# A change to a kernel

A Trainium2 kernel in Tile for eight cores. Each change is traced through the code before it is run; then its result is given, and at the end why.

## The inputs

From the reference program:

~~~python
kernel_name = 'mk_adj_preln_d2_adj_512_86c548'
def setup_float32(seed: int = 0):
    np.random.seed(seed)
    _w = jnp.asarray
    def _rec_inputs():
        import jax
        import jax.numpy as jnp
        _gk = jax.random.key(0)
        x = -0.0003929 + 0.9999 * jax.random.normal(jax.random.fold_in(_gk, 1), (32, 512, 512), jnp.float32)
        _w = (1.0 + jnp.arange(512, dtype=jnp.float32)) ** -0.5
        _w = _w / _w.mean()
        _pij = jnp.clip(0.0078125 * _w[:, None] * _w[None, :], 0.0, 1.0)
        _a = jax.random.uniform(jax.random.fold_in(_gk, 2), (512, 512)) < _pij
        _a = jnp.logical_or(_a, jnp.eye(512, dtype=bool))
        _af = _a.astype(jnp.float32)
        _af = _af * jax.random.uniform(jax.random.fold_in(_gk, 3), (512, 512), jnp.float32, 0.05, 1)
        adj = _af
        return x, adj
    x, adj = _rec_inputs()
    def _L0_gnn_setup():
        import jax, jax.numpy as jnp
        import numpy as np
        B, N, D, O = (8, 4096, 512, 512)
        key = jax.random.key(0)
        k1, k2, k3, k4 = jax.random.split(key, 4)
        x = jax.random.normal(k1, (B, N, D), dtype=jnp.float32)
        adj = jax.random.uniform(k2, (N, N), dtype=jnp.float32)
        weight = jax.random.normal(k3, (D, O), dtype=jnp.float32) * 0.02
        bias = jax.random.normal(k4, (O,), dtype=jnp.float32) * 0.02
        return {'x': x, 'adj': adj, 'weight': weight, 'bias': bias}
    _L0_gnn_all = _L0_gnn_setup()
    _L0_gnn_in = {k: v for k, v in _L0_gnn_all.items() if k in ('weight', 'bias', )}
    del _L0_gnn_all
    def _L1_gnn_setup():
        import jax, jax.numpy as jnp
        import numpy as np
        B, N, D, H = (4, 2048, 512, 8)
        HD = D // H
        key = jax.random.key(0)
        ks = jax.random.split(key, 10)
        x = jax.random.normal(ks[0], (B, N, D), dtype=jnp.float32)
        adj = (jax.random.uniform(ks[1], (N, N)) < 0.1).astype(jnp.float32)
        s = 1.0 / np.sqrt(D)
        Wq = jax.random.normal(ks[2], (D, D), dtype=jnp.float32) * s
        Wk = jax.random.normal(ks[3], (D, D), dtype=jnp.float32) * s
        Wv = jax.random.normal(ks[4], (D, D), dtype=jnp.float32) * s
        Wo = jax.random.normal(ks[5], (D, D), dtype=jnp.float32) * s
        bq = jnp.zeros((D,), jnp.float32)
        bk = jnp.zeros((D,), jnp.float32)
        bv = jnp.zeros((D,), jnp.float32)
        bo = jnp.zeros((D,), jnp.float32)
        return {'x': x, 'adj': adj, 'Wq': Wq, 'bq': bq, 'Wk': Wk, 'bk': bk, 'Wv': Wv, 'bv': bv, 'Wo': Wo, 'bo': bo}
    _L1_gnn_all = _L1_gnn_setup()
    _L1_gnn_in = {k: v for k, v in _L1_gnn_all.items() if k in ('Wq', 'bq', 'Wk', 'bk', 'Wv', 'bv', 'Wo', 'bo', )}
    del _L1_gnn_all
    return {
        "x": x,
        "adj": adj,
        "L0_gnn_weight": _L0_gnn_in["weight"],
        "L0_gnn_bias": _L0_gnn_in["bias"],
        "L1_gnn_Wq": _L1_gnn_in["Wq"],
        "L1_gnn_bq": _L1_gnn_in["bq"],
        "L1_gnn_Wk": _L1_gnn_in["Wk"],
        "L1_gnn_bk": _L1_gnn_in["bk"],
        "L1_gnn_Wv": _L1_gnn_in["Wv"],
        "L1_gnn_bv": _L1_gnn_in["bv"],
        "L1_gnn_Wo": _L1_gnn_in["Wo"],
        "L1_gnn_bo": _L1_gnn_in["bo"],
    }
def setup_inputs():
    return {k: jnp.asarray(v).astype(jnp.bfloat16) for k, v in setup_float32(0).items()}
~~~

## The kernel

This version passes the check below.

~~~python
from concourse import mybir
from concourse.masks import make_identity
from concourse.libnrt import PhysicalAddress, get_dma_mask_from_physical, logical_to_physical_core_id
FP32 = mybir.dt.float32
BF16 = mybir.dt.bfloat16
ACT = mybir.ActivationFunctionType
ALU = mybir.AluOpType
AX = mybir.AxisListType
P = 128
T = 4
N = 512
H = 8
HD = 64
NB = 4
EPS = 1e-5
def input_shard_spec():
    return {"x": (("core_a", "core_b", "hbm"), None, None)}
def kernel(tc, ins, outs):
    from contextlib import ExitStack
    nc = tc.nc
    x, adj, out = ins["x"], ins["adj"], outs[0]
    with ExitStack() as stack:
        pool = lambda name, bufs, **k: stack.enter_context(tc.tile_pool(name=name, bufs=bufs, **k))
        const = pool("const", 1)
        one = pool("one", 1)
        work = pool("work", 2)
        small = pool("small", 3)
        ppool = pool("pp", 12)
        xpool = pool("xx", 3)
        psS = stack.enter_context(tc.psum_pool(name="psS", bufs=2))
        psM = stack.enter_context(tc.psum_pool(name="psM", bufs=3))
        psO = stack.enter_context(tc.psum_pool(name="psO", bufs=1))
        xs = [const.tile([P, T, N], BF16, name=f"xt{b}") for b in range(NB)]
        x_v = [x[b, :, :].rearrange("(t p) d -> p t d", p=P) for b in range(NB)]
        adj_n = const.tile([P, T, N], BF16, name="adj_n")
        adj_v = adj[:, :].rearrange("(t p) m -> p t m", p=P)
        W = {}
        def load_w(k, eng):
            w = const.tile([P, T, N], BF16, name="w_" + k)
            eng.dma_start(out=w[:], in_=ins[k][:, :].rearrange("(t p) o -> p t o", p=P))
            W[k] = w
        x_tile = lambda t, eng: eng.dma_start(out=xs[0][:, t, :], in_=x_v[0][:, t, :])
        x_tile(0, nc.sync)
        x_tile(2, nc.scalar)
        x_tile(1, nc.sync)
        x_tile(3, nc.scalar)
        nc.sync.dma_start(out=adj_n[:, 0:2, :], in_=adj_v[:, 0:2, :])
        nc.scalar.dma_start(out=adj_n[:, 2:4, :], in_=adj_v[:, 2:4, :])
        b0 = const.tile([P, N], BF16, name="b0")
        load_w("L0_gnn_weight", nc.sync)
        nc.scalar.dma_start(out=b0[:], in_=ins["L0_gnn_bias"][:].partition_broadcast(P))
        load_w("L1_gnn_Wq", nc.sync)
        load_w("L1_gnn_Wk", nc.sync)
        load_w("L1_gnn_Wv", nc.sync)
        nc.sync.dma_start(out=xs[1][:], in_=x_v[1])
        load_w("L1_gnn_Wo", nc.sync)
        bo = const.tile([P, N], BF16, name="bo")
        nc.sync.dma_start(out=bo[:], in_=ins["L1_gnn_bo"][:].partition_broadcast(P))
        nc.sync.dma_start(out=xs[2][:], in_=x_v[2])
        nc.sync.dma_start(out=xs[3][:], in_=x_v[3])
        pid = nc.sync.partition_id()
        ident = const.tile([P, P], BF16, name="ident")
        make_identity(nc, ident[:])
        halves = const.tile([P, T], FP32, name="halves")
        nc.gpsimd.memset(halves[:], -0.5)
        bcol = const.tile([P, 3, T], BF16, name="bcol")
        for i, k in enumerate(("L1_gnn_bq", "L1_gnn_bk", "L1_gnn_bv")):
            nc.gpsimd.dma_start(out=bcol[:, i, :], in_=ins[k][:].rearrange("(t p) -> p t", p=P))
        bcf = const.tile([P, 3, T], FP32, name="bcf")
        zeros = const.tile([P, N], BF16, name="zeros")
        nc.vector.memset(zeros[:], 0.0)
        ones = const.tile([1, P], BF16, name="ones")
        nc.vector.memset(ones[:], 1.0)
        now = [0.0]
        pend = []
        seq = [0]
        def at(dt, fn):
            seq[0] += 1
            pend.append((now[0] + dt, seq[0], fn))
        def adv(dt):
            end = now[0] + dt
            while True:
                due = [e for e in pend if e[0] <= end]
                if not due:
                    break
                e = min(due, key=lambda e: e[:2])
                pend.remove(e)
                now[0] = max(now[0], e[0])
                e[2]()
            now[0] = end
        done = set()
        def need(*keys):
            for k in keys:
                while k not in done:
                    adv(0.1)
        def flush():
            while pend:
                adv(1.0)
        adjT = const.tile([P, T, N], BF16, name="adjT")
        ET = const.tile([P, T, N], BF16, name="ET")
        bo2 = const.tile([P, N], FP32, name="bo2")
        vaug = []
        for i in range(2):
            v = const.tile([P, T, H, HD + 1], BF16, name=f"vaug{i}")
            nc.gpsimd.memset(v[:, :, :, HD : HD + 1], 1.0)
            vaug.append(v)
        def transpose4(dst, src, evac):
            ps = psM.tile([P, T, P], BF16, name="mm")
            for c in range(T):
                nc.tensor.transpose(ps[:, c, :], src[:, c * P : (c + 1) * P], ident[:])
            adv(0.3)
            evac(dst, ps[:])
        def group(lhs, rhs, evac, i):
            ps = psM.tile([P, N], FP32, name="mm")
            for c in range(T):
                nc.tensor.matmul(ps[:], lhs(c, i), rhs(c), start=c == 0, stop=c == T - 1)
            adv(1.06)
            evac(i, ps)
        e_n = one.tile([P, T, N], BF16, name="e_n")
        m_n = xpool.tile([P, T, N], FP32, name="x2")
        nmxs = {}
        def mask_rows(t):
            amax = small.tile([P, 1], FP32, name="amax")
            nc.vector.tensor_reduce(out=amax[:], in_=adj_n[:, t, :], axis=AX.X, op=ALU.max)
            nc.vector.tensor_scalar(m_n[:, t, :], adj_n[:, t, :], -1.0, 1e9, ALU.add, ALU.mult)
            nmxs[t] = small.tile([P, 1], FP32, name="nmx", bufs=4)
            nc.vector.tensor_scalar(nmxs[t][:], amax[:], -1.0, -1e9, ALU.add, ALU.mult)
        def mask_exp(t):
            nc.scalar.activation(e_n[:, t, :], m_n[:, t, :], ACT.Exp, bias=nmxs[t][:])
        def mask_T(t):
            transpose4(ET[:, :, t * P : (t + 1) * P], e_n[:, t, :], nc.vector.tensor_copy)
        def make_bo2():
            bvb = const.tile([P, T, P], BF16, name="bvb")
            nc.vector.tensor_copy(bvb[:], bcol[:, 2, :].unsqueeze(2).to_broadcast([P, T, P]))
            group(
                lambda c, i: bvb[:, c, :],
                lambda c: W["L1_gnn_Wo"][:, c, :],
                lambda i, ps: nc.vector.tensor_tensor(bo2[:], ps[:], bo[:], ALU.add),
                0,
            )
        def ln_tile(src):
            st = small.tile([P, 6], FP32, name="st", bufs=8)
            mv = small.tile([P, 2], FP32, name="mv", bufs=8)
            nc.vector.bn_stats(st[:], src)
            nc.vector.bn_aggr(mv[:], st[:])
            ve = small.tile([P, 1], FP32, name="ve", bufs=8)
            nc.vector.tensor_scalar(ve[:], mv[:, 1:2], EPS, None, ALU.add)
            rs = small.tile([P, 1], FP32, name="rs", bufs=8)
            nc.gpsimd.tensor_tensor(rs[:], ve[:], halves[:, 0:1], ALU.pow)
            return mv, rs
        hs, xbs, yTs, hns, hTs, qs, ks, ys, oTs = ({} for _ in range(9))
        def tile_of(d, b, name, pool=None):
            if b not in d:
                d[b] = (pool or one).tile([P, T, N], BF16, name=name)
            return d[b]
        def ln1(b, t):
            xt = xs[b]
            h = tile_of(hs, b, "h", work)
            mv, rs = ln_tile(xt[:, t, :])
            nm = small.tile([P, 1], FP32, name="nm", bufs=8)
            def mid():
                nc.vector.scalar_tensor_tensor(nm[:], mv[:, 0:1], -1.0, rs[:], ALU.mult, ALU.mult)
            def fin():
                nc.scalar.activation(h[:, t, :], xt[:, t, :], ACT.Relu, scale=rs[:], bias=nm[:])
                done.add(("h", b, t))
            at(2.0, mid)
            at(3.4, fin)
        def add_b0(b, t):
            if t == 0:
                xbs[b] = xpool.tile([P, T, N], FP32, name="x2")
            nc.gpsimd.tensor_tensor(xbs[b][:, t, :], xs[b][:, t, :], b0[:], ALU.add)
        def add_bo2(b, t):
            nc.gpsimd.tensor_tensor(xbs[b][:, t, :], xbs[b][:, t, :], bo2[:], ALU.add)
        def yT_(b, i):
            yT = tile_of(yTs, b, "yT")
            need(*(("h", b, t) for t in range(T)))
            h = hs[b]
            group(lambda c, i: h[:, c, i * P : (i + 1) * P], lambda c: adjT[:, c, :], lambda i, ps: nc.scalar.copy(yT[:, i, :], ps[:]), i)
        def L0_(b, i):
            hn = tile_of(hns, b, "hn")
            xb, yT = xbs[b], yTs[b]
            def evac(i, ps):
                nc.vector.tensor_tensor(xb[:, i, :], ps[:], xb[:, i, :], ALU.add)
                mv, rs = ln_tile(xb[:, i, :])
                def fin():
                    nc.vector.tensor_scalar(hn[:, i, :], xb[:, i, :], mv[:, 0:1], rs[:], ALU.subtract, ALU.mult)
                    done.add(("hn", b, i))
                at(2.4, fin)
            group(lambda c, i: yT[:, c, i * P : (i + 1) * P], lambda c: W["L0_gnn_weight"][:, c, :], evac, i)
        def hT_(b, t):
            need(("hn", b, t))
            hT = tile_of(hTs, b, "hT")
            transpose4(hT[:, :, t * P : (t + 1) * P], hns[b][:, t, :], lambda d, s: nc.scalar.activation(d, s, ACT.Relu))
        def qk_(b, i, j, on_dve):
            z = tile_of((qs, ks)[j], b, "qT" if j == 0 else "kT", work)
            w = W["L1_gnn_Wq" if j == 0 else "L1_gnn_Wk"]
            hT = hTs[b]
            def evac(i, ps):
                if on_dve:
                    nc.vector.tensor_scalar(z[:, i, :], ps[:], bcf[:, j, i : i + 1], None, ALU.add)
                else:
                    nc.scalar.activation(z[:, i, :], ps[:], ACT.Identity, bias=bcf[:, j, i : i + 1])
            group(lambda c, i: w[:, c, i * P : (i + 1) * P], lambda c: hT[:, c, :], evac, i)
        def q_(b, i):
            qk_(b, i, 0, False)
        def k_(b, i):
            qk_(b, i, 1, False)
        def v_(b, i):
            v, hT = vaug[b % 2], hTs[b]
            group(
                lambda c, i: hT[:, c, i * P : (i + 1) * P],
                lambda c: W["L1_gnn_Wv"][:, c, :],
                lambda i, ps: nc.vector.tensor_copy(v[:, i, :, 0:HD], ps[:].rearrange("p (h d) -> p h d", h=H)),
                i,
            )
        def scores(b, s):
            hp, kt2 = s // 2, s % 2
            qT, kT = qs[b], ks[b]
            tiles = []
            for kt in (2 * kt2, 2 * kt2 + 1):
                ps = psS.tile([P, 2, N], FP32, name="S")
                for i in range(2):
                    sl = slice(i * HD, (i + 1) * HD)
                    nc.tensor.matmul(ps[:, i, :], kT[sl, hp, kt * P : (kt + 1) * P], qT[sl, hp, :], start=True, stop=True, tile_position=(i * HD, 0))
                tiles.append((kt, ps))
            adv(0.65)
            for n, (kt, ps) in enumerate(tiles):
                pe = work.tile([P, 2, N], BF16, name="pe", bufs=3)
                nc.scalar.activation(pe[:], ps[:], ACT.Exp, scale=0.125)
                pt = ppool.tile([P, 2, N], BF16, name="pt")
                pts.setdefault((b, hp), []).append(pt)
                def mult(pe=pe, pt=pt, kt=kt):
                    nc.vector.tensor_tensor(pt[:], pe[:], ET[:, kt, :].unsqueeze(1).to_broadcast([P, 2, N]), ALU.mult)
                    done.add(("p", b, hp, kt))
                at(1.2 + 0.95 * n, mult)
        def av(b, hd):
            need(*(("p", b, hd // 2, kt) for kt in range(T)))
            v, on, pt = vaug[b % 2], ons[b], pts[b, hd // 2]
            po = psO.tile([P, T, HD + 1], FP32, name="O")
            for qt in range(T):
                for kt in range(T):
                    nc.tensor.matmul(po[:, qt, :], pt[kt][:, hd % 2, qt * P : (qt + 1) * P], v[:, kt, hd, :], start=kt == 0, stop=kt == T - 1)
            adv(0.7)
            ri = small.tile([P, T, 1], FP32, name="ri")
            nc.vector.reciprocal(ri[:], po[:, :, HD : HD + 1])
            nc.vector.tensor_tensor(on[:, :, hd, :], po[:, :, 0:HD], ri[:].to_broadcast([P, T, HD]), ALU.mult)
        def av_half(b, hp, qh):
            need(*(("p", b, hp, kt, qh) for kt in range(T)))
            v, on, pt = vaug[b % 2], ons[b], pts[b, hp, qh]
            po = psO.tile([P, 2, 2, HD + 1], FP32, name="O")
            for i in range(2):
                for j in range(2):
                    for kt in range(T):
                        nc.tensor.matmul(
                            po[:, i, j, :], pt[kt // 2][:, i, kt % 2, j * P : (j + 1) * P], v[:, kt, 2 * hp + i, :], start=kt == 0, stop=kt == T - 1
                        )
            adv(0.7)
            ri = small.tile([P, 2, 2, 1], FP32, name="ri")
            nc.vector.reciprocal(ri[:], po[:, :, :, HD : HD + 1])
            nc.vector.tensor_tensor(
                on[:, 2 * qh : 2 * qh + 2, 2 * hp : 2 * hp + 2, :].rearrange("p q h d -> p h q d"),
                po[:, :, :, 0:HD],
                ri[:].to_broadcast([P, 2, 2, HD]),
                ALU.mult,
            )
        def scores_half(b, hp, qh):
            qT, kT = qs[b], ks[b]
            sets = []
            Q = N // 2
            for kt2 in range(2):
                ps = psS.tile([P, 2, 2, Q], FP32, name="S")
                for j in range(2):
                    kt = 2 * kt2 + j
                    for i in range(2):
                        sl = slice(i * HD, (i + 1) * HD)
                        nc.tensor.matmul(ps[:, i, j, :], kT[sl, hp, kt * P : (kt + 1) * P], qT[sl, hp, qh * Q : (qh + 1) * Q], start=True, stop=True, tile_position=(i * HD, 0))
                sets.append((kt2, ps))
            adv(0.65)
            for n, (kt2, ps) in enumerate(sets):
                pe = work.tile([P, 2, 2, Q], BF16, name="pe", bufs=3)
                nc.scalar.activation(pe[:], ps[:], ACT.Exp, scale=0.125)
                pt = ppool.tile([P, 2, 2, Q], BF16, name="pt")
                pts.setdefault((b, hp, qh), []).append(pt)
                def mult(pe=pe, pt=pt, kt2=kt2):
                    nc.vector.tensor_tensor(
                        pt[:], pe[:], ET[:, 2 * kt2 : 2 * kt2 + 2, qh * Q : (qh + 1) * Q].unsqueeze(1).to_broadcast([P, 2, 2, Q]), ALU.mult
                    )
                    for kt in (2 * kt2, 2 * kt2 + 1):
                        done.add(("p", b, hp, kt, qh))
                at(1.2 + 0.95 * n, mult)
        def oT_(b, t):
            oT = tile_of(oTs, b, "oT")
            transpose4(oT[:, :, t * P : (t + 1) * P], ons[b][:, t, :, :].rearrange("p h d -> p (h d)"), nc.scalar.copy)
        def Wo_(b, i):
            y = tile_of(ys, b, "y", work)
            oT, xb = oTs[b], xbs[b]
            group(
                lambda c, i: oT[:, c, i * P : (i + 1) * P],
                lambda c: W["L1_gnn_Wo"][:, c, :],
                lambda i, ps: nc.vector.tensor_tensor(y[:, i, :], ps[:], xb[:, i, :], ALU.add),
                i,
            )
        pieces = [(b, t, t + 2) for b in range(NB - 1) for t in (0, 2)] + [(NB - 1, t, t + 1) for t in range(T)]
        every = {(b, t0): nc.dram_tensor(f"every{b}_{t0}", [8, t1 - t0, P, N], BF16) for b, t0, t1 in pieces}
        phys_of = [[logical_to_physical_core_id(r, k, trn_type="TRN2") for r in range(128)] for k in range(2)]
        def send(b, t0, t1):
            y = ys[b]
            dst = every[b, t0]
            sem = cc.sems[pieces.index((b, t0, t1))]
            for arm in tc.SwitchCoreId([E.Pool], n=256):
                rank = arm.logical % 8
                target = phys_of[arm.node_id_4 & 1][arm.logical - rank]
                mask = get_dma_mask_from_physical(arm.pa.phys, target)
                if rank:
                    pa = PhysicalAddress.from_phys(target)
                    cc.remote_dma(
                        dst[rank, :, :, :].rearrange("t p d -> p t d"),
                        y[:, t0:t1, :],
                        remote_sem=sem,
                        pid=pa.pnc,
                        routing_id=pa.rid,
                        dma_engine_mask=mask,
                    )
                else:
                    cc.wait_entry_barrier(synchronizes=[])
                    total = 0
                    for k in range(1, 8):
                        total += bin(get_dma_mask_from_physical(phys_of[arm.node_id_4 & 1][arm.logical + k], target)).count("1")
                    cc.wait_inc(sem, total, acquire=[dst[:, :, :, :]])
            outv = out[:, :, :].rearrange("(r b) (t p) d -> b r t p d", b=NB, p=P)[b]
            nc.sync.dma_start(out=outv[0, t0:t1, :, :].rearrange("t p d -> p t d"), in_=y[:, t0:t1, :], cond=pid == 0)
            return dst, outv
        def store(b, t0, t1, sent):
            dst, outv = sent
            n = t1 - t0
            nc.sync.dma_start(
                out=outv[1:8, t0:t1, :, :].rearrange("r t p d -> r (t p d)"),
                in_=dst[1:8, :, :, :].rearrange("r t p d -> r (t p d)"),
                cond=pid == 0,
            )
        E = mybir.EngineType
        ons, pts = {}, {}
        n_ = lambda f, *idx: [(f, 1, i) for i in idx]
        b_ = lambda f, *idx: [(f, 0, i) for i in idx]
        p_ = lambda f, *idx: [(f, -1, i) for i in idx]
        cc = stack.enter_context(
            tc.collective(replica_groups=[list(range(8))], shared_outs=[e[:, :, :, :] for e in every.values()], sems=len(pieces))
        )
        def ship(b, t0, t1):
            sent = send(b, t0, t1)
            store(b, t0, t1, sent)
        def S_(b, i):
            scores(b, i)
        def av_(b, hd):
            av(b, hd)
        def ln1_(b, i):
            ln1(b, i)
        def x0_(b, i):
            add_b0(b, i)
        def x2_(b, i):
            add_bo2(b, i)
        def ship_(b, i):
            at(0.8, lambda: ship(b, i, i + 2))
        def bo2_(b, i):
            if b == 0:
                make_bo2()
        def window(b, plan):
            for f, d, i in plan:
                if 0 <= b + d < NB:
                    f(b + d, i)
        PLAN = (
            p_(av_, 6) + b_(v_, 0) + b_(S_, 0) + n_(x0_, 0) + b_(v_, 1, 2) + p_(av_, 7) + b_(v_, 3)
            + b_(S_, 1) + b_(bo2_, 0) + n_(x0_, 1) + b_(q_, 1) + p_(oT_, 0, 1) + b_(x2_, 0, 1) + b_(k_, 1) + p_(oT_, 2, 3)
            + b_(S_, 2) + n_(x0_, 2) + b_(av_, 0) + p_(Wo_, 0, 1) + p_(ship_, 0) + b_(q_, 2) + b_(x2_, 2, 3)
            + b_(S_, 3) + n_(x0_, 3) + b_(av_, 1) + b_(k_, 2) + n_(yT_, 0, 1)
            + b_(S_, 4) + [(ln1_, 2, 0)] + b_(av_, 2) + n_(yT_, 2, 3) + b_(q_, 3)
            + b_(S_, 5) + [(ln1_, 2, 1)] + b_(av_, 3) + b_(k_, 3) + n_(L0_, 0, 1)
            + b_(S_, 6) + [(ln1_, 2, 2)] + b_(av_, 4) + n_(L0_, 2, 3)
            + b_(S_, 7) + [(ln1_, 2, 3)] + b_(av_, 5) + n_(hT_, 0, 1) + p_(Wo_, 2) + n_(hT_, 2, 3) + p_(Wo_, 3) + p_(ship_, 2)
            + n_(q_, 0) + n_(k_, 0)
        )
        FIRST = [(ln1_, 1, i) for i in range(T)]
        def hS(b, i):
            scores_half(b, i % T, i // T)
        def avA(b, hp):
            av_half(b, hp, 0)
        def avB(b, hp):
            av_half(b, hp, 1)
        def tail_(b, i):
            at(0.8, lambda: ship(b, i, i + 1))
        LAST = (
            p_(av_, 6) + b_(v_, 0) + b_(hS, 0) + b_(x2_, 0, 1) + b_(q_, 1) + p_(av_, 7) + b_(k_, 1)
            + b_(v_, 1) + b_(hS, 1) + b_(x2_, 2, 3) + b_(v_, 2) + p_(oT_, 0, 1) + b_(v_, 3) + p_(oT_, 2, 3) + p_(Wo_, 0)
            + b_(avA, 0) + p_(Wo_, 1) + p_(ship_, 0) + b_(q_, 2) + b_(k_, 2)
            + p_(Wo_, 2) + b_(hS, 2) + b_(avA, 1) + p_(Wo_, 3) + p_(ship_, 2) + b_(q_, 3) + b_(k_, 3)
            + b_(hS, 3) + b_(avA, 2) + b_(hS, 4) + b_(avA, 3) + b_(hS, 5) + b_(oT_, 0, 1) + b_(avB, 0)
            + b_(Wo_, 0) + b_(tail_, 0) + b_(hS, 6) + b_(Wo_, 1) + b_(tail_, 1) + b_(avB, 1)
            + b_(hS, 7) + b_(avB, 2, 3) + b_(oT_, 2, 3)
            + b_(Wo_, 2) + b_(tail_, 2) + b_(Wo_, 3) + b_(tail_, 3)
        )
        def dummy(n):
            ps = psM.tile([P, N], FP32, name="mm")
            for _ in range(n):
                nc.tensor.matmul(ps[:], zeros[:, 0:P], zeros[:], start=True, stop=True)
        def startup():
            h = tile_of(hs, 0, "h", work)
            yT = tile_of(yTs, 0, "yT")
            hn = tile_of(hns, 0, "hn")
            x2 = xbs[0] = xpool.tile([P, T, N], FP32, name="x2")
            def chain(src, relu):
                st = [small.tile([P, 6], FP32, name="st", bufs=8) for _ in range(T)]
                mv = [small.tile([P, 2], FP32, name="mv", bufs=8) for _ in range(T)]
                ve = [small.tile([P, 1], FP32, name="ve", bufs=8) for _ in range(T)]
                rs = [small.tile([P, 1], FP32, name="rs", bufs=8) for _ in range(T)]
                nm = [small.tile([P, 1], FP32, name="nm", bufs=8) for _ in range(T)]
                for t in range(T + 2):
                    if t < T:
                        nc.vector.bn_stats(st[t][:], src(t))
                        nc.vector.bn_aggr(mv[t][:], st[t][:])
                        nc.vector.tensor_scalar(ve[t][:], mv[t][:, 1:2], EPS, None, ALU.add)
                        nc.gpsimd.tensor_tensor(rs[t][:], ve[t][:], halves[:, 0:1], ALU.pow)
                    u = t - 1
                    if 0 <= u < T:
                        nc.vector.scalar_tensor_tensor(nm[u][:], mv[u][:, 0:1], -1.0, rs[u][:], ALU.mult, ALU.mult)
                        relu(u, rs[u][:], nm[u][:])
            dummy(12)
            for t in range(T):
                ps = psM.tile([P, T, P], BF16, name="mm")
                for c in range(T):
                    nc.tensor.transpose(ps[:, c, :], adj_n[:, t, c * P : (c + 1) * P], ident[:])
                if t < 2:
                    nc.scalar.copy(adjT[:, :, t * P : (t + 1) * P], ps[:])
                else:
                    at(0, lambda t=t, ps=ps: nc.vector.tensor_copy(adjT[:, :, t * P : (t + 1) * P], ps[:]))
            chain(
                lambda t: xs[0][:, t, :],
                lambda t, rs, nm: nc.scalar.activation(h[:, t, :], xs[0][:, t, :], ACT.Relu, scale=rs, bias=nm),
            )
            adv(0)
            for t in range(T):
                mask_rows(t)
            pss = [psS.tile([P, 2, N], FP32, name="S") for _ in range(2)]
            for c in range(T):
                for i in range(T):
                    nc.tensor.matmul(pss[i // 2][:, i % 2, :], h[:, c, i * P : (i + 1) * P], adjT[:, c, :], start=c == 0, stop=c == T - 1)
            for i in range(T):
                (nc.vector.tensor_copy if i % 2 else nc.scalar.copy)(yT[:, i, :], pss[i // 2][:, i % 2, :])
            for t in range(T):
                mask_exp(t)
            l0 = [psM.tile([P, N], FP32, name="mm") for _ in range(2)]
            l0s = psS.tile([P, 2, N], FP32, name="S")
            l0 = [l0[0][:], l0[1][:], l0s[:, 0, :], l0s[:, 1, :]]
            for i in range(T):
                nc.tensor.matmul(l0[i], ident[:], xs[0][:, i, :], start=True, stop=False)
                nc.tensor.matmul(l0[i], ones[:], b0[0:1, :], start=False, stop=False)
                for c in range(T):
                    nc.tensor.matmul(l0[i], yT[:, c, i * P : (i + 1) * P], W["L0_gnn_weight"][:, c, :], start=False, stop=c == T - 1)
            chain(
                lambda t: l0[t],
                lambda t, rs, nm: nc.scalar.activation(hn[:, t, :], l0[t], ACT.Relu, scale=rs, bias=nm),
            )
            for t in range(T):
                done.add(("hn", 0, t))
            nc.vector.tensor_copy(bcf[:], bcol[:])
            for t in range(T):
                mask_T(t)
                nc.vector.tensor_copy(x2[:, t, :], l0[t])
                hT_(0, t)
            q_(0, 0)
            k_(0, 0)
        with tc.manual_schedule(engines={E.PE, E.DVE, E.Activation, E.Pool}):
            startup()
            for b in range(NB):
                ons[b] = work.tile([P, T, H, HD], BF16, name="on")
                if b == 0:
                    plan = list(PLAN)
                    marks = [k for k, e in enumerate(plan) if e[0] is S_][:T]
                    for t, k in reversed(list(enumerate(marks))):
                        plan.insert(k + 1, FIRST[t])
                    window(b, plan)
                else:
                    window(b, PLAN if b < NB - 1 else LAST)
            flush()
~~~

## The check

Each version is built for the chip and then run in the instruction-level simulator with its race detector on. The run must end, and the outputs must be finite and agree with the reference within bounds. A version can fail by a data race, a semaphore race, a deadlock, NaN or inf, wrong values, a read of memory that it has not written, or a refusal by the build. The simulator fills memory that was never written with NaN and refuses most reads of bytes that still belong to an earlier tile. Tile gives a tile its slot at its first write; tiles of one tag take their slots in the order in which the code first writes them, while other ready work may be reordered; a deadlock over slots is found when the kernel is built.

## Change 1, to the kernel above

~~~diff
--- before.py
+++ after.py
@@ -129,24 +129,25 @@
             nc.scalar.activation(e_n[:, t, :], m_n[:, t, :], ACT.Exp, bias=nmxs[t][:])
         def mask_T(t):
             transpose4(ET[:, :, t * P : (t + 1) * P], e_n[:, t, :], nc.vector.tensor_copy)
+        bvb = const.tile([P, T, P], BF16, name="bvb")
         def make_bo2():
-            bvb = const.tile([P, T, P], BF16, name="bvb")
-            nc.vector.tensor_copy(bvb[:], bcol[:, 2, :].unsqueeze(2).to_broadcast([P, T, P]))
             group(
                 lambda c, i: bvb[:, c, :],
                 lambda c: W["L1_gnn_Wo"][:, c, :],
                 lambda i, ps: nc.vector.tensor_tensor(bo2[:], ps[:], bo[:], ALU.add),
                 0,
             )
-        def ln_tile(src):
-            st = small.tile([P, 6], FP32, name="st", bufs=8)
-            mv = small.tile([P, 2], FP32, name="mv", bufs=8)
-            nc.vector.bn_stats(st[:], src)
-            nc.vector.bn_aggr(mv[:], st[:])
-            ve = small.tile([P, 1], FP32, name="ve", bufs=8)
-            nc.vector.tensor_scalar(ve[:], mv[:, 1:2], EPS, None, ALU.add)
-            rs = small.tile([P, 1], FP32, name="rs", bufs=8)
-            nc.gpsimd.tensor_tensor(rs[:], ve[:], halves[:, 0:1], ALU.pow)
+        def ln_pair(srcs):
+            st = small.tile([P, 2, 6], FP32, name="st", bufs=4)
+            mv = small.tile([P, 2, 2], FP32, name="mv", bufs=4)
+            ve = small.tile([P, 2], FP32, name="ve", bufs=4)
+            rs = small.tile([P, 2], FP32, name="rs", bufs=4)
+            for j in range(2):
+                nc.vector.bn_stats(st[:, j, :], srcs[j])
+            for j in range(2):
+                nc.vector.bn_aggr(mv[:, j, :], st[:, j, :])
+            nc.vector.tensor_scalar(ve[:], mv[:, :, 1], EPS, None, ALU.add)
+            nc.gpsimd.tensor_tensor(rs[:], ve[:], halves[:, 0:2], ALU.pow)
             return mv, rs
         hs, xbs, yTs, hns, hTs, qs, ks, ys, oTs = ({} for _ in range(9))
         def tile_of(d, b, name, pool=None):
@@ -156,15 +157,16 @@
         def ln1(b, t):
             xt = xs[b]
             h = tile_of(hs, b, "h", work)
-            mv, rs = ln_tile(xt[:, t, :])
-            nm = small.tile([P, 1], FP32, name="nm", bufs=8)
+            mv, rs = ln_pair([xt[:, t + j, :] for j in range(2)])
+            nm = small.tile([P, 2], FP32, name="nm", bufs=4)
             def mid():
-                nc.vector.scalar_tensor_tensor(nm[:], mv[:, 0:1], -1.0, rs[:], ALU.mult, ALU.mult)
-            def fin():
-                nc.scalar.activation(h[:, t, :], xt[:, t, :], ACT.Relu, scale=rs[:], bias=nm[:])
-                done.add(("h", b, t))
-            at(2.0, mid)
-            at(3.4, fin)
+                nc.vector.scalar_tensor_tensor(nm[:], mv[:, :, 0], -1.0, rs[:], ALU.mult, ALU.mult)
+            def fin(j):
+                nc.scalar.activation(h[:, t + j, :], xt[:, t + j, :], ACT.Relu, scale=rs[:, j : j + 1], bias=nm[:, j : j + 1])
+                done.add(("h", b, t + j))
+            at(3.0, mid)
+            at(4.5, lambda: fin(0))
+            at(6.0, lambda: fin(1))
         def add_b0(b, t):
             if t == 0:
                 xbs[b] = xpool.tile([P, T, N], FP32, name="x2")
@@ -181,11 +183,14 @@
             xb, yT = xbs[b], yTs[b]
             def evac(i, ps):
                 nc.vector.tensor_tensor(xb[:, i, :], ps[:], xb[:, i, :], ALU.add)
-                mv, rs = ln_tile(xb[:, i, :])
-                def fin():
-                    nc.vector.tensor_scalar(hn[:, i, :], xb[:, i, :], mv[:, 0:1], rs[:], ALU.subtract, ALU.mult)
-                    done.add(("hn", b, i))
-                at(2.4, fin)
+                if i % 2 == 0:
+                    return
+                mv, rs = ln_pair([xb[:, i - 1, :], xb[:, i, :]])
+                def fin(j):
+                    nc.vector.tensor_scalar(hn[:, i - 1 + j, :], xb[:, i - 1 + j, :], mv[:, j, 0:1], rs[:, j : j + 1], ALU.subtract, ALU.mult)
+                    done.add(("hn", b, i - 1 + j))
+                at(2.6, lambda: fin(0))
+                at(2.7, lambda: fin(1))
             group(lambda c, i: yT[:, c, i * P : (i + 1) * P], lambda c: W["L0_gnn_weight"][:, c, :], evac, i)
         def hT_(b, t):
             need(("hn", b, t))
@@ -370,16 +375,15 @@
                     f(b + d, i)
         PLAN = (
             p_(av_, 6) + b_(v_, 0) + b_(S_, 0) + n_(x0_, 0) + b_(v_, 1, 2) + p_(av_, 7) + b_(v_, 3)
-            + b_(S_, 1) + b_(bo2_, 0) + n_(x0_, 1) + b_(q_, 1) + p_(oT_, 0, 1) + b_(x2_, 0, 1) + b_(k_, 1) + p_(oT_, 2, 3)
+            + b_(S_, 1) + [(ln1_, 2, 0)] + n_(x0_, 1) + b_(q_, 1, ) + b_(k_, 1) + p_(oT_, 0, 1) + b_(x2_, 0, 1) + b_(bo2_, 0) + p_(oT_, 2, 3)
             + b_(S_, 2) + n_(x0_, 2) + b_(av_, 0) + p_(Wo_, 0, 1) + p_(ship_, 0) + b_(q_, 2) + b_(x2_, 2, 3)
-            + b_(S_, 3) + n_(x0_, 3) + b_(av_, 1) + b_(k_, 2) + n_(yT_, 0, 1)
-            + b_(S_, 4) + [(ln1_, 2, 0)] + b_(av_, 2) + n_(yT_, 2, 3) + b_(q_, 3)
-            + b_(S_, 5) + [(ln1_, 2, 1)] + b_(av_, 3) + b_(k_, 3) + n_(L0_, 0, 1)
-            + b_(S_, 6) + [(ln1_, 2, 2)] + b_(av_, 4) + n_(L0_, 2, 3)
-            + b_(S_, 7) + [(ln1_, 2, 3)] + b_(av_, 5) + n_(hT_, 0, 1) + p_(Wo_, 2) + n_(hT_, 2, 3) + p_(Wo_, 3) + p_(ship_, 2)
+            + b_(S_, 3) + [(ln1_, 2, 2)] + n_(x0_, 3) + b_(av_, 1) + b_(k_, 2) + n_(yT_, 0, 1)
+            + b_(S_, 4) + b_(av_, 2) + n_(yT_, 2, 3) + b_(q_, 3)
+            + b_(S_, 5) + b_(av_, 3) + n_(L0_, 0) + b_(k_, 3) + n_(L0_, 1)
+            + b_(S_, 6) + n_(L0_, 2) + b_(av_, 4) + n_(L0_, 3) + n_(hT_, 0, 1)
+            + b_(S_, 7) + b_(av_, 5) + p_(Wo_, 2, 3) + n_(hT_, 2, 3) + p_(ship_, 2)
             + n_(q_, 0) + n_(k_, 0)
         )
-        FIRST = [(ln1_, 1, i) for i in range(T)]
         def hS(b, i):
             scores_half(b, i % T, i // T)
         def avA(b, hp):
@@ -389,10 +393,10 @@
         def tail_(b, i):
             at(0.8, lambda: ship(b, i, i + 1))
         LAST = (
-            p_(av_, 6) + b_(v_, 0) + b_(hS, 0) + b_(x2_, 0, 1) + b_(q_, 1) + p_(av_, 7) + b_(k_, 1)
-            + b_(v_, 1) + b_(hS, 1) + b_(x2_, 2, 3) + b_(v_, 2) + p_(oT_, 0, 1) + b_(v_, 3) + p_(oT_, 2, 3) + p_(Wo_, 0)
-            + b_(avA, 0) + p_(Wo_, 1) + p_(ship_, 0) + b_(q_, 2) + b_(k_, 2)
-            + p_(Wo_, 2) + b_(hS, 2) + b_(avA, 1) + p_(Wo_, 3) + p_(ship_, 2) + b_(q_, 3) + b_(k_, 3)
+            p_(av_, 6) + b_(v_, 0) + b_(hS, 0) + b_(x2_, 0, 1) + p_(av_, 7) + b_(q_, 1) + p_(oT_, 0, 1) + b_(k_, 1) + p_(oT_, 2, 3)
+            + b_(hS, 1) + b_(x2_, 2, 3) + p_(Wo_, 0, 1) + p_(ship_, 0) + b_(v_, 1) + p_(Wo_, 2, 3) + p_(ship_, 2) + b_(v_, 2, 3)
+            + b_(avA, 0) + b_(q_, 2) + b_(k_, 2) + b_(avA, 1)
+            + b_(hS, 2) + b_(q_, 3) + b_(k_, 3)
             + b_(hS, 3) + b_(avA, 2) + b_(hS, 4) + b_(avA, 3) + b_(hS, 5) + b_(oT_, 0, 1) + b_(avB, 0)
             + b_(Wo_, 0) + b_(tail_, 0) + b_(hS, 6) + b_(Wo_, 1) + b_(tail_, 1) + b_(avB, 1)
             + b_(hS, 7) + b_(avB, 2, 3) + b_(oT_, 2, 3)
@@ -462,22 +466,18 @@
             for t in range(T):
                 done.add(("hn", 0, t))
             nc.vector.tensor_copy(bcf[:], bcol[:])
+            nc.vector.tensor_copy(bvb[:], bcol[:, 2, :].unsqueeze(2).to_broadcast([P, T, P]))
             for t in range(T):
                 mask_T(t)
                 nc.vector.tensor_copy(x2[:, t, :], l0[t])
                 hT_(0, t)
+                if t % 2 == 0:
+                    ln1(1, t)
             q_(0, 0)
             k_(0, 0)
         with tc.manual_schedule(engines={E.PE, E.DVE, E.Activation, E.Pool}):
             startup()
             for b in range(NB):
                 ons[b] = work.tile([P, T, H, HD], BF16, name="on")
-                if b == 0:
-                    plan = list(PLAN)
-                    marks = [k for k, e in enumerate(plan) if e[0] is S_][:T]
-                    for t, k in reversed(list(enumerate(marks))):
-                        plan.insert(k + 1, FIRST[t])
-                    window(b, plan)
-                else:
-                    window(b, PLAN if b < NB - 1 else LAST)
+                window(b, PLAN if b < NB - 1 else LAST)
             flush()
~~~

### Trace

1. Hunks in diff order.
 - `bvb` becomes a `const` tile made outside `make_bo2`; the fill copy leaves `make_bo2`.
 - `ln_tile` becomes `ln_pair`, with tags `st`, `mv`, `ve`, `rs` in `small`, wider shapes and `bufs=4`.
 - `ln1` handles rows t and t+1, with `nm` [P, 2], `mid` at 3.0, and `fin` at 4.5 and 6.0.
 - `L0_` evacuation normalises a pair on odd i.
 - `PLAN`: `ln1_` entries move to S_1 and S_3 with indices 0 and 2; `b_(bo2_, 0)` moves; the `k_`, `L0_`, `hT_` and `Wo_` order changes. `FIRST` goes.
 - `LAST` is reordered.
 - `startup` fills `bvb` and calls `ln1(1, 0)` and `ln1(1, 2)`.
 - The main loop loses the insertion of `FIRST`.

2. `bvb`. The writer is now `nc.vector.tensor_copy(bvb[:], bcol[:, 2, :]...)` in `startup`, after the DMAs that fill `bcol`. The reader is the `make_bo2` group in window 0. The write precedes the read in program order and Tile orders the two engines. This closes.

3. `ln_pair` operands. `mv[:, :, 1]` is [P, 2] with step 2, `ve` is [P, 2], and `halves[:, 0:2]` is [P, 2] out of [P, 4], all memset to -0.5. The pow runs on GpSimd over SBUF only. `bn_aggr` for j reads `st[:, j, :]`, written just before. For `nm`, `mv[:, :, 0]` and `rs[:]` are both [P, 2]. The `fin` scalars are [P, 1] slices. Shapes agree.

4. Do four slots suffice where the `chain` tiles ask for eight under the same tags? How the builder settles two counts for one tag is not on the page. With four, one `ln1` pair keeps `rs` and `nm` to 6.0. In `startup`, pairs (1, 0) and (1, 2) are issued about 1.2 apart, so two are live. In a window, pairs arise at S_1, S_3, after L0 row 1 and after L0 row 3. The printed lives never need five, so no slot cycle appears.

5. Are the `h` keys all set? `yT_` needs `("h", b, 0..3)`. For batch 1 the two `startup` calls set rows 0-1 and 2-3. In window 0, `(ln1_, 2, 0)` and `(ln1_, 2, 2)` set batch 2; window 1 sets batch 3; window 2 gives 4, which the guard `0 <= b + d < NB` drops. `h` has two slots in `work`: batch 2 takes the slot of batch 0, whose matmul readers are in `startup`, and batch 3 the slot of batch 1, read in window 0. This closes.

6. `L0_` pairing. For i=0 the evacuation adds into `xb[:, 0, :]` and returns; for i=1 it normalises rows 0 and 1; for i=3, rows 2 and 3. `n_(L0_, 2)`, `av_ 4`, `n_(L0_, 3)`, then `n_(hT_, 0, 1)` need keys 0 and 1, queued by L0 row 1. `hT_ 2, 3` come after L0 row 3. `need` advances the clock until the key is set. No endless wait.

7. `bo2`. The sole writer is the evacuation in `make_bo2`: `nc.vector.tensor_tensor(bo2[:], ps[:], bo[:], ALU.add)`. The reader is `add_bo2`: `nc.gpsimd.tensor_tensor(xbs[b][:, t, :], xbs[b][:, t, :], bo2[:], ALU.add)`. Is the writer still ahead of the first reader? Before, the S_1 line held `b_(bo2_, 0) + ... + b_(x2_, 0, 1)`. Now it holds `p_(oT_, 0, 1) + b_(x2_, 0, 1) + b_(bo2_, 0) + p_(oT_, 2, 3)`.

8. Window 0 by hand: `v_ 0`, `S_ 0`, `x0_ 0` for batch 1, `v_ 1, 2, 3`, `S_ 1`, `ln1(2, 0)`, `x0_ 1`, `q_ 1`, `k_ 1`. The `p_` entries give batch -1 and are dropped. Then `x2_(0, 0)` and `x2_(0, 1)`: `b_` has offset 0, so the guard admits batch 0, and each reads all 512 columns of `bo2` directly, with no `at` delay. Only afterwards does `bo2_(0, 0)` reach `make_bo2`. `startup` fills `bvb` but not `bo2`, and no other line writes `bo2`.

9. Could the dependency tracking reverse the pair? Tile derives read-after-write from the accesses in traced order. At the two reads there is no earlier write to wait for; the later write is write-after-read and would itself wait for the reads. GpSimd also issues in the listed order under `manual_schedule`. So the first two `add_bo2` calls read a tile with no first write, hence without a slot and without data. Later calls, `x2_(0, 2)` and `(0, 3)`, do follow the write.

10. `LAST` order for batch 3. `hS 0` uses q and k row 0 from window 2; `hS 1` follows `q_ 1` and `k_ 1`; `avA 0` follows `v_ 0` to `v_ 3` and `hS 0`; `avA 1` follows `hS 1`; `hS 2` follows `q_ 2` and `k_ 2`; `hS 3` follows row 3. `p_(Wo_, 0, 1)` follows `oT_ 0` to `3` of batch 2. `pe` has three slots: between `hS 2` and `hS 3` two groups of 1.06 plus 0.65 pass, beyond the 2.15 of the second `mult`. No fault here.

11. The `ship` entries: `p_(Wo_, 2, 3) + n_(hT_, 2, 3) + p_(ship_, 2)` still has `y` rows 2 and 3 written before `send`. Each `(b, t)` piece is shipped once, and the semaphore index is unchanged. This closes.

12. Weighing. The only fault found is that `add_bo2` for batch 0, rows 0 and 1, reads `bo2` before its only writer, on every schedule. Were bytes delivered at all, NaN fill would spread through `xbs[0]` to `y`, but the read itself comes first, so an unwritten read is forecast over NaN in an output.

Verdict before the run: it reads memory that it has not written, or goes out of bounds (chance of passing: 3 in 100).

### Result

The version was refused by the build.

~~~text
AssertionError: In a pool, same tags must have the same bufs, align_bytes and offset, but bufs 4 != 8 or align_bytes 32 != 32 or offset None != None for st
~~~

## Trying a fix

The message says that tiles of one tag in one pool must agree on bufs, and that `st` is asked for with 4 and with 8. In `small`, change 1 makes `ln_pair` ask for `st`, `mv`, `ve` and `rs` with bufs=4, and `ln1` for `nm` with bufs=4, while `chain` in `startup` still asks for all five with bufs=8. `st` is only the first to clash. One count per tag is needed; 8 suits the unchanged `chain`, whose lists hold four tiles each, and cannot tighten the pairs. A second fault is mended too: steps 7 to 9 show that the `PLAN` line of `S_ 1` puts `b_(x2_, 0, 1)` before `b_(bo2_, 0)`, the only writer of `bo2`. Those two entries must swap.

~~~diff
--- before.py
+++ after.py
@@ -139,8 +139,8 @@
             )
         def ln_pair(srcs):
-            st = small.tile([P, 2, 6], FP32, name="st", bufs=4)
-            mv = small.tile([P, 2, 2], FP32, name="mv", bufs=4)
-            ve = small.tile([P, 2], FP32, name="ve", bufs=4)
-            rs = small.tile([P, 2], FP32, name="rs", bufs=4)
+            st = small.tile([P, 2, 6], FP32, name="st", bufs=8)
+            mv = small.tile([P, 2, 2], FP32, name="mv", bufs=8)
+            ve = small.tile([P, 2], FP32, name="ve", bufs=8)
+            rs = small.tile([P, 2], FP32, name="rs", bufs=8)
             for j in range(2):
                 nc.vector.bn_stats(st[:, j, :], srcs[j])
@@ -159,5 +159,5 @@
             h = tile_of(hs, b, "h", work)
             mv, rs = ln_pair([xt[:, t + j, :] for j in range(2)])
-            nm = small.tile([P, 2], FP32, name="nm", bufs=4)
+            nm = small.tile([P, 2], FP32, name="nm", bufs=8)
             def mid():
                 nc.vector.scalar_tensor_tensor(nm[:], mv[:, :, 0], -1.0, rs[:], ALU.mult, ALU.mult)
@@ -376,5 +376,5 @@
         PLAN = (
             p_(av_, 6) + b_(v_, 0) + b_(S_, 0) + n_(x0_, 0) + b_(v_, 1, 2) + p_(av_, 7) + b_(v_, 3)
-            + b_(S_, 1) + [(ln1_, 2, 0)] + n_(x0_, 1) + b_(q_, 1, ) + b_(k_, 1) + p_(oT_, 0, 1) + b_(x2_, 0, 1) + b_(bo2_, 0) + p_(oT_, 2, 3)
+            + b_(S_, 1) + [(ln1_, 2, 0)] + n_(x0_, 1) + b_(q_, 1, ) + b_(k_, 1) + p_(oT_, 0, 1) + b_(bo2_, 0) + b_(x2_, 0, 1) + p_(oT_, 2, 3)
             + b_(S_, 2) + n_(x0_, 2) + b_(av_, 0) + p_(Wo_, 0, 1) + p_(ship_, 0) + b_(q_, 2) + b_(x2_, 2, 3)
             + b_(S_, 3) + [(ln1_, 2, 2)] + n_(x0_, 3) + b_(av_, 1) + b_(k_, 2) + n_(yT_, 0, 1)
~~~

All five shared tags now ask for 8 slots, and `make_bo2` writes `bo2` before any `add_bo2` reads it. The wider `st` rows pad to 64 bytes instead of 32, so eight slots add 256 bytes per partition, which is small. Pairs never hold more than a few slots. What remains is a fault that the refusal hid: an unusual operand shape such as `mv[:, :, 1]`, or a slot cycle in the reordered `PLAN` and `LAST`. None was found by hand. Chance of passing: 85 in 100.

The patched version passed the check.

The pass confirms that one count per tag satisfies the builder and that no further fault met the check. It was not run on a chip. The patch cures the refused counts, and the only order it adds is that the first two `add_bo2` calls follow `make_bo2`; it gives up the change's smaller count of 4 for the pair tiles. Lowering `chain` to 4 would be another place to mend, not run. The `PLAN` swap was not tested alone, so the run does not prove it was needed.

## Why change 1 failed

The rule comes from the message: a tag has one set of slots in its pool, so every request for it must name the same count, and likewise the same `align_bytes` and `offset`. A larger shape is no objection, since the slots are sized to the tag's largest tile. The old `ln_tile` and `ln1` asked for 8 as `chain` does, which protected all five tags in the passing kernel.

For `bo2` the rule is that Tile orders a read only after writes already traced, so `make_bo2` has to be listed before the first `add_bo2`. The build never reached that fault.

On a chip. The build refuses this version, so no program exists and nothing reaches a chip.

The trace in hindsight. Step 4 went wrong. It saw "the `chain` tiles ask for eight under the same tags", said that how the builder settles two counts "is not on the page", and passed on to slot lifetimes, as if some count would be chosen. The printed code held both requests in one pool, where a tag has one set of slots; two counts for one set contradict each other, and the `ln1` calls in `startup` make them meet.

Steps 7 to 9 name a second fault, `add_bo2` reading `bo2` before `make_bo2` writes it. The order is as traced, and the patched version does not have it, but a build refusal precedes any read; its outcome was not run alone. Step 12 called it "the only fault found" and so forecast an unwritten read where the build refused first.

Step 10 holds on `pe`: both `mult` calls of `hS 2` are emitted before `hS 3` writes its `pe` tiles, and the patched version keeps the same `LAST`.

To carry over. When a helper's tiles change `bufs`, search the same pool for every other `tile()` call with that tag, which in this kernel is the tile's name, here the copies in `chain`, and compare the counts before reasoning about lifetimes.
